# First-layer latent attention: ordering of the Pool engine's constant set-up, and the host layout of the padded value up-projection

A Trainium2 kernel in raw Bass, reviewed for correctness before it was run.

## The reference

~~~python
import numpy as np
import jax
import jax.numpy as jnp
def _softmax(x, axis=-1):
    return jax.nn.softmax(x, axis=axis)
def _gelu(x):
    return jax.nn.gelu(x, approximate=True)
def _silu(x):
    return jax.nn.silu(x)
def _sigmoid(x):
    return jax.nn.sigmoid(x)
def _layernorm(x, axis=-1, eps=1e-05):
    m = jnp.mean(x, axis=axis, keepdims=True)
    v = jnp.var(x, axis=axis, keepdims=True)
    return (x - m) / jnp.sqrt(v + eps)
def _scatter_add(tgt, idx, src, axis=0):
    return tgt.at[idx].add(src)
def _segment_sum(src, seg, n):
    return jax.ops.segment_sum(src, seg, n)
kernel_name = 'mk_macaron_d2_jaxref_r8_3435a4'
def setup_inputs(seed: int=0):
    np.random.seed(seed)
    _w = jnp.asarray
    def _L0_attn_setup():
        import jax, jax.numpy as jnp
        import numpy as np
        D_MODEL, N_HEADS, N_KV, HEAD_DIM, D_LAT = (128, 8, 2, 128, 32)
        N_REP = N_HEADS // N_KV
        B, T = (2, 256)
        key = jax.random.key(seed)
        ks = jax.random.split(key, 8)
        s = lambda fan_in: 1.0 / np.sqrt(fan_in)
        return {'x': jax.random.normal(ks[0], (B, T, D_MODEL), jnp.float32), 'wq': jax.random.normal(ks[1], (D_MODEL, N_HEADS * HEAD_DIM), jnp.float32) * s(D_MODEL), 'wk_down': jax.random.normal(ks[2], (D_MODEL, N_KV * D_LAT), jnp.float32) * s(D_MODEL), 'wv_down': jax.random.normal(ks[3], (D_MODEL, N_KV * D_LAT), jnp.float32) * s(D_MODEL), 'wk_up': jax.random.normal(ks[4], (D_LAT, HEAD_DIM), jnp.float32) * s(D_LAT), 'wv_up': jax.random.normal(ks[5], (D_LAT, HEAD_DIM), jnp.float32) * s(D_LAT), 'wo': jax.random.normal(ks[6], (N_HEADS * HEAD_DIM, D_MODEL), jnp.float32) * s(N_HEADS * HEAD_DIM)}
    _L0_attn_in = _L0_attn_setup()
    def _L0_ffn_setup():
        import jax, jax.numpy as jnp
        import numpy as np
        B, T, D, E = (4, 128, 128, 8)
        HD = 4 * D
        key = jax.random.key(seed)
        k1, k2, k3, k4 = jax.random.split(key, 4)
        std = 0.5 * D ** (-0.5)
        bound = 3.0 ** 0.5 * std
        x = jax.random.normal(k1, (B, T, D), dtype=jnp.float32)
        router_w = jax.random.normal(k2, (E, D), dtype=jnp.float32) * 0.02
        expert_fc = jax.random.uniform(k3, (E, D, HD), dtype=jnp.float32, minval=-bound, maxval=bound)
        expert_proj = jax.random.normal(k4, (E, D, HD), dtype=jnp.float32) * 0.02
        return {'x': x, 'router_w': router_w, 'expert_fc': expert_fc, 'expert_proj': expert_proj}
    _L0_ffn_in = _L0_ffn_setup()
    def _L1_attn_setup():
        import jax, jax.numpy as jnp
        import numpy as np
        H = 16
        G = 4
        THETA = 10000.0
        def _rope(x, cos, sin):
            x0 = x[..., ::2]
            x1 = x[..., 1::2]
            r0 = x0 * cos - x1 * sin
            r1 = x0 * sin + x1 * cos
            return jnp.stack([r0, r1], axis=-1).reshape(x.shape)
        key = jax.random.key(seed)
        ks = jax.random.split(key, 5)
        B, S, D = (2, 256, 128)
        return {'x': jax.random.normal(ks[0], (B, S, D), jnp.float32), 'Wq': jax.random.normal(ks[1], (D, D), jnp.float32) * 0.02, 'Wk': jax.random.normal(ks[2], (D, D // G), jnp.float32) * 0.02, 'Wv': jax.random.normal(ks[3], (D, D // G), jnp.float32) * 0.02, 'Wo': jax.random.normal(ks[4], (D, D), jnp.float32) * 0.02}
    _L1_attn_in = _L1_attn_setup()
    def _L1_ffn_setup():
        import jax, jax.numpy as jnp
        import numpy as np
        TOPK = 4
        key = jax.random.key(seed)
        ks = jax.random.split(key, 9)
        B, T, D = (4, 256, 128)
        E, H = (32, 128)
        HS = H * TOPK
        s = lambda k, shape, fan: jax.random.normal(k, shape, dtype=jnp.float32) / np.sqrt(fan)
        return {'x': jax.random.normal(ks[0], (B, T, D), dtype=jnp.float32), 'router_w': s(ks[1], (E, D), D), 'router_bias': jnp.zeros((E,), dtype=jnp.float32), 'gate_w': s(ks[2], (E, H, D), D), 'up_w': s(ks[3], (E, H, D), D), 'down_w': s(ks[4], (E, D, H), H), 'sgate_w': s(ks[5], (HS, D), D), 'sup_w': s(ks[6], (HS, D), D), 'sdown_w': s(ks[7], (D, HS), HS)}
    _L1_ffn_in = _L1_ffn_setup()
    _d = {'L0_attn_x': _L0_attn_in['x'], 'L0_attn_wq': _L0_attn_in['wq'], 'L0_attn_wk_down': _L0_attn_in['wk_down'], 'L0_attn_wv_down': _L0_attn_in['wv_down'], 'L0_attn_wk_up': _L0_attn_in['wk_up'], 'L0_attn_wv_up': _L0_attn_in['wv_up'], 'L0_attn_wo': _L0_attn_in['wo'], 'L0_ffn_router_w': _L0_ffn_in['router_w'], 'L0_ffn_expert_fc': _L0_ffn_in['expert_fc'], 'L0_ffn_expert_proj': _L0_ffn_in['expert_proj'], 'L1_attn_Wq': _L1_attn_in['Wq'], 'L1_attn_Wk': _L1_attn_in['Wk'], 'L1_attn_Wv': _L1_attn_in['Wv'], 'L1_attn_Wo': _L1_attn_in['Wo'], 'L1_ffn_router_w': _L1_ffn_in['router_w'], 'L1_ffn_router_bias': _L1_ffn_in['router_bias'], 'L1_ffn_gate_w': _L1_ffn_in['gate_w'], 'L1_ffn_up_w': _L1_ffn_in['up_w'], 'L1_ffn_down_w': _L1_ffn_in['down_w'], 'L1_ffn_sgate_w': _L1_ffn_in['sgate_w'], 'L1_ffn_sup_w': _L1_ffn_in['sup_w'], 'L1_ffn_sdown_w': _L1_ffn_in['sdown_w']}
    _x0 = _d['L0_attn_x']
    _d['L0_attn_x'] = jax.random.normal(jax.random.fold_in(jax.random.key(seed), 1), (16, 256, 128), dtype=_x0.dtype)
    del _x0
    return _d
def reference(L0_attn_x, L0_attn_wq, L0_attn_wk_down, L0_attn_wv_down, L0_attn_wk_up, L0_attn_wv_up, L0_attn_wo, L0_ffn_router_w, L0_ffn_expert_fc, L0_ffn_expert_proj, L1_attn_Wq, L1_attn_Wk, L1_attn_Wv, L1_attn_Wo, L1_ffn_router_w, L1_ffn_router_bias, L1_ffn_gate_w, L1_ffn_up_w, L1_ffn_down_w, L1_ffn_sgate_w, L1_ffn_sup_w, L1_ffn_sdown_w):
    def _L0_attn_ref(x, wq, wk_down, wv_down, wk_up, wv_up, wo):
        import jax, jax.numpy as jnp
        import numpy as np
        D_MODEL, N_HEADS, N_KV, HEAD_DIM, D_LAT = (128, 8, 2, 128, 32)
        N_REP = N_HEADS // N_KV
        B, T = (2, 256)
        Bq, Tq, _ = x.shape
        scale = HEAD_DIM ** (-0.5)
        q = (x @ wq).reshape(Bq, Tq, N_KV, N_REP, HEAD_DIM)
        k_lat = (x @ wk_down).reshape(Bq, Tq, N_KV, D_LAT)
        v_lat = (x @ wv_down).reshape(Bq, Tq, N_KV, D_LAT)
        k = jnp.einsum('bkhl,ld->bkhd', k_lat, wk_up)
        v = jnp.einsum('bkhl,ld->bkhd', v_lat, wv_up)
        scores = jnp.einsum('bqhrd,bkhd->bhrqk', q, k) * scale
        causal = jnp.tril(jnp.ones((Tq, Tq), dtype=bool))
        scores = jnp.where(causal, scores, jnp.finfo(scores.dtype).min)
        probs = jax.nn.softmax(scores, axis=-1)
        y = jnp.einsum('bhrqk,bkhd->bqhrd', probs, v)
        y = y.reshape(Bq, Tq, N_HEADS * HEAD_DIM)
        return y @ wo
    def _L0_ffn_ref(x, router_w, expert_fc, expert_proj):
        import jax, jax.numpy as jnp
        import numpy as np
        B, T, D, E = (4, 128, 128, 8)
        HD = 4 * D
        logits = jnp.einsum('btd,ed->bte', x, router_w)
        probs = jax.nn.softmax(logits, axis=-1)
        expert_ids = jnp.argmax(probs, axis=-1)
        mask = jax.nn.one_hot(expert_ids, E, dtype=x.dtype)
        h = jnp.einsum('btd,edh->ebth', x, expert_fc)
        h = jnp.square(jax.nn.relu(h))
        out_e = jnp.einsum('ebth,edh->ebtd', h, expert_proj)
        output = jnp.einsum('ebtd,bte->btd', out_e, mask)
        return output
    def _L1_attn_ref(x, Wq, Wk, Wv, Wo):
        import jax, jax.numpy as jnp
        import numpy as np
        H = 16
        G = 4
        THETA = 10000.0
        def _rope(x, cos, sin):
            x0 = x[..., ::2]
            x1 = x[..., 1::2]
            r0 = x0 * cos - x1 * sin
            r1 = x0 * sin + x1 * cos
            return jnp.stack([r0, r1], axis=-1).reshape(x.shape)
        B, S, D = x.shape
        hd = D // H
        Hkv = H // G
        q = x @ Wq
        k = x @ Wk
        v = x @ Wv
        k = jnp.repeat(k.reshape(B, S, Hkv, hd), G, axis=2)
        v = jnp.repeat(v.reshape(B, S, Hkv, hd), G, axis=2)
        inv = 1.0 / THETA ** (jnp.arange(0, D, 2, dtype=jnp.float32) / D)
        ang = jnp.arange(S, dtype=jnp.float32)[:, None] * inv[None, :]
        q = _rope(q, jnp.cos(ang)[None], jnp.sin(ang)[None])
        angk = ang[:, :hd // 2]
        k = _rope(k, jnp.cos(angk)[None, :, None, :], jnp.sin(angk)[None, :, None, :])
        q = q.reshape(B, S, H, hd).transpose(0, 2, 1, 3)
        k = k.transpose(0, 2, 1, 3)
        v = v.transpose(0, 2, 1, 3)
        scores = jnp.einsum('bhqd,bhkd->bhqk', q, k) / jnp.sqrt(jnp.float32(D))
        p = jax.nn.softmax(scores, axis=-1)
        o = jnp.einsum('bhqk,bhkd->bhqd', p, v)
        o = o.transpose(0, 2, 1, 3).reshape(B, S, D)
        return o @ Wo
    def _L1_ffn_ref(x, router_w, router_bias, gate_w, up_w, down_w, sgate_w, sup_w, sdown_w):
        import jax, jax.numpy as jnp
        import numpy as np
        TOPK = 4
        B, T, D = x.shape
        flat = x.reshape(B * T, D)
        logits = flat.astype(jnp.float32) @ router_w.T + router_bias
        scores = jax.nn.softmax(logits, axis=-1)
        topk_scores, topk_idx = jax.lax.top_k(scores, TOPK)
        topk_scores = topk_scores / jnp.clip(topk_scores.sum(axis=-1, keepdims=True), 1e-12, None)
        h = jax.nn.silu(jnp.einsum('nd,ehd->neh', flat, gate_w)) * jnp.einsum('nd,ehd->neh', flat, up_w)
        expert_out = jnp.einsum('neh,edh->ned', h, down_w)
        sel = jnp.take_along_axis(expert_out, topk_idx[:, :, None], axis=1)
        out = (sel * topk_scores.astype(flat.dtype)[:, :, None]).sum(axis=1)
        out = out + jax.nn.silu(flat @ sgate_w.T) * (flat @ sup_w.T) @ sdown_w.T
        return out.reshape(B, T, D)
    x = L0_attn_x
    x = x + 0.5 * _L0_ffn_ref(_layernorm(x, axis=-1), L0_ffn_router_w, L0_ffn_expert_fc, L0_ffn_expert_proj)
    x = x + _L0_attn_ref(_layernorm(x, axis=-1), L0_attn_wq, L0_attn_wk_down, L0_attn_wv_down, L0_attn_wk_up, L0_attn_wv_up, L0_attn_wo)
    x = x + 0.5 * _L0_ffn_ref(_layernorm(x, axis=-1), L0_ffn_router_w, L0_ffn_expert_fc, L0_ffn_expert_proj)
    x = x + 0.5 * _L1_ffn_ref(_layernorm(x, axis=-1), L1_ffn_router_w, L1_ffn_router_bias, L1_ffn_gate_w, L1_ffn_up_w, L1_ffn_down_w, L1_ffn_sgate_w, L1_ffn_sup_w, L1_ffn_sdown_w)
    x = x + _L1_attn_ref(_layernorm(x, axis=-1), L1_attn_Wq, L1_attn_Wk, L1_attn_Wv, L1_attn_Wo)
    x = x + 0.5 * _L1_ffn_ref(_layernorm(x, axis=-1), L1_ffn_router_w, L1_ffn_router_bias, L1_ffn_gate_w, L1_ffn_up_w, L1_ffn_down_w, L1_ffn_sgate_w, L1_ffn_sup_w, L1_ffn_sdown_w)
    return x
_drawn_inputs = setup_inputs
def setup_inputs(seed=0):
    import zlib
    import numpy as np
    out = dict(_drawn_inputs(seed))
    spreads = {'L1_ffn_router_bias': (0.0, 0.1)}
    factors = {'L1_attn_Wq': 8.0, 'L1_attn_Wk': 8.0, 'L1_attn_Wv': 7.826, 'L1_attn_Wo': 6.846}
    for name, (base, spread) in spreads.items():
        noise = np.random.default_rng([zlib.crc32(name.encode()), seed]).standard_normal(out[name].shape)
        drawn = base * np.exp(spread * noise) if base else spread * noise
        out[name] = jnp.asarray(drawn.astype(out[name].dtype))
    for name, factor in factors.items():
        out[name] = (out[name] * factor).astype(out[name].dtype)
    return out
~~~

## The kernel before

This version failed with a data race:

~~~text
RaceCondition: Serialization hazard (Pool instruction with Q7 core 6 writing SBUF partitions 96-111 then Pool instruction with Q7 core 0 writing SBUF partitions 96-111): the earlier instruction is Pool instruction #83 and engine Pool is only synchronized with Pool instructions through #81 when the current instruction issues; two Q7 cores both reading, or both writing, the same 16 SBUF partitions at the same time can corrupt data and hang the Pool engine (seen on trn2 hardware). Make the Pool engine wait for the earlier instruction's completion before it issues the current one.
Earlier instruction:
I-1379 :  PL TensorScalarAffineSelect out=[dt.bfloat16@AREA_set+20480:[[30720, 128], [1, 512]]] in=[R[Pool_val_-246811958_1380], dt.float32@AREA_set+6144:[[15360, 128], [1, 512]]] base=0 pattern=[[0, 4], [1, 128]] channel_multiplier=-1 compare_op=AluOpType.is_ge fill_value=nan  update:S[attn0_constants]++1
Current instruction:
I-1382 :  PL Memset out=[dt.float16@XH_set+786432:[[8192, 1], [1, 8192]]] mode=Const constant=29696  update:S[attn0_constants]++1
~~~

Parts that the change does not touch are left out, as marked.

~~~python
import numpy as np
import concourse.bass as bass
from concourse import mybir
from contextlib import ExitStack
F32, F16, BF16, I32, U32 = (mybir.dt.float32, mybir.dt.float16, mybir.dt.bfloat16, mybir.dt.int32,
                            mybir.dt.uint32)
ALU = mybir.AluOpType
ACT = mybir.ActivationFunctionType
AX = mybir.AxisListType
P = 128
D = 128
TOKENS = 4096
NT = TOKENS // P
GT = 4
NG = NT // GT
GC = GT * P
EPS = 1e-5
SX, SW, SP = 2.0 ** 8, 2.0 ** 8, 2.0 ** 10
LOGSP = 10 * float(np.log(2.0))
ROUND = 2.0 ** 23
RSQRT_SEED = float(0x5f3759df)
class Moe:
# ... lines 23 to 35 left out
AREA_WORDS = 15360
SC = 4
HEADS, KV, LAT = 8, 2, 32
BATCH = 16
UNITS = BATCH * KV
ZERO_PIECES = {"top1": 1, "top4": 24}
PHASES = ["moe0", "attn0", "moe0", "moe1", "attn1", "moe1"]
# ... lines 43 to 64 left out
def build(nc, a, out, phases=None):
    phases = phases or PHASES
    ctx = ExitStack()
    with ctx:
        def sb(name, shape, dt):
            return ctx.enter_context(nc.sbuf_tensor(name, shape, dt))
        def signal(name):
            return Signal(ctx.enter_context(nc.semaphore(name)))
        X = sb("X", [P, NT * D], F32)
        XH = sb("XH", [P, NT * 2 * D], F16)
        XT = sb("XT", [P, NG * 2 * GC], F16)
        XH4 = XH[:, :].rearrange("p (t h d) -> p t h d", h=2, d=D)
        FC = [sb(f"FC{i}", [P, L0.E * 512], F16) for i in range(2)]
        PJ = [sb(f"PJ{i}", [P, L0.E * 512], F16) for i in range(2)]
        WG = [sb(f"WG{i}", [P, L1.E * P], F16) for i in range(2)]
        WU = [sb(f"WU{i}", [P, L1.E * P], F16) for i in range(2)]
        WD = [sb(f"WD{i}", [P, L1.E * P], F16) for i in range(2)]
        SG = [sb(f"SG{i}", [P, SC * P], F16) for i in range(2)]
        SU = [sb(f"SU{i}", [P, SC * P], F16) for i in range(2)]
        SD = [sb(f"SD{i}", [P, SC * D], F16) for i in range(2)]
        RW = {L.tag: [sb(f"RW{L.tag}{i}", [P, L.E], F16) for i in range(2)] for L in (L0, L1)}
        BIAS = sb("BIAS", [P, L1.E], F32)
        IDH = sb("IDH", [P, P], F16)
        IDF = sb("IDF", [P, P], F32)
        TRI = sb("TRI", [P, P], F16)
        ONES = sb("ONES", [P, P], F16)
        IOTAE = sb("IOTAE", [P, L1.E], F32)
        IOTAB = sb("IOTAB", [P, 1], F32)
        STAT = sb("STAT", [P, NT, 6], F32)
        MEAN, VAR, TMPS, RSTD, ZSUM = (sb(n, [P, NT], F32) for n in ("MEAN", "VAR", "TMPS", "RSTD", "ZSUM"))
        HVAR = sb("HVAR", [P, NT], F32)
        HALFNEG = sb("HALFNEG", [P, NT], F32)
        M8 = sb("M8", [P, NT, 8], F32)
        I8 = sb("I8", [P, NT, 8], U32)
        IF = sb("IF", [P, NT, 8], F32)
        CNT = sb("CNT", [P, L1.E + 1], F32)
        NBE, BEND, ADJ, CMP = (sb(n, [P, L1.E], F32) for n in ("NBE", "BEND", "ADJ", "CMP"))
        SPARE = sb("SPARE", [P, 1], F32)
        BEX = sb("BEX", [P, 1], F32)
        BTAB = sb("BTAB", [1, 2 * P], I32)
        DST = sb("DST", [P, NT * 4], F32)
        DSI = [sb(f"DSI{i}", [P, NT * 4], I32) for i in range(3)]
        ROW = sb("ROW", [P, NT * 4], I32)
        W4 = sb("W4", [P, NT, 4], F32)
        ZERO = sb("ZERO", [P, GT * 2 * D], F16)
        AREA = sb("AREA", [P, AREA_WORDS], F32)
# ... lines 111 to 125 left out
        LNT = area([2, GC], F32, 0)
        LG = area([L1.E * NT], F32)
        EX = area([L1.ET], F32)
        OH = [area([L1.ET], F16) for _ in range(4)]
        MH = area([L1.ET], F16)
        CUM = area([L1.ET], F32)
        SLOT = area([L1.ET], F32)
        PICK = area([L1.ET], F32)
        XG = area([4, 4 * 2 * D], F16, 0)
        XTB = area([2, 4 * 2 * P], F16)
        HA = area([1024], F32)
        HF = area([2, 1024], F32)
        HH = [area([2, 2048], F16) for _ in range(2)]
        YS = area([2, 4 * D], F32)
        YG = area([2, GT * 4 * D], F32)
        QS = area([3, 2048], F16, 0)
        PF = area([2, 1536], F32)
        PB0 = [area([2, 1536], F16) for _ in range(2)]
        AQ = [area([KV * P], F16) for _ in range(2)]
        WVO = [area([KV * D], F16) for _ in range(2)]
        WK = [area([KV * 96], F16) for _ in range(2)]
        WV = [area([KV * LAT], F16) for _ in range(2)]
        MASK = area([512], BF16)
        MASKT = area([512], BF16)
        IDB = area([P], BF16)
        MT = area([2, 256], F16)
# ... lines 152 to 156 left out
        OHL = [area([256], F16) for _ in range(2)]
        OTB0 = area([512], F16)
        VP0 = area([NT, KV * 65], F16)
        QHL = area([2, 1024], F16)
        KS = XH[:, :].rearrange("p (b v k) -> p b v k", v=KV, k=256)
        WST0 = PF[:, :, :].rearrange("p a b -> p (a b)")
        WQT, WOH, WKS, WVS, WUK, WUV = (WST0[:, c:c + n] for c, n in (
            (0, 1024), (1024, 1024), (2048, 192), (2240, 64), (2304, 32), (2336, 512)))
        MASKF = PB0[0][:, :, :].rearrange("p a b -> p (a b)")[:, 0:1024].bitcast(F32)
        AW = [area([352], F16, 0), area([352], F16)]
        AO = [area([D], F16) for _ in range(2)]
        COS, SIN = (area([2, 160], F32) for _ in range(2))
        LNSP = area([1], F32)
        RT = area([2, 160], F32)
        RF = area([2, 160], F32)
        QP = [area([16, 32], F16) for _ in range(4)]
        KP = area([4, 2, 32], F16)
        KT = area([4, 2, 2 * P], F16)
        VP = area([NT, 68], F16)
        QT1, QT2 = (area([2, 512], F16) for _ in range(2))
        MX = area([2, 16], F32)
        PF1 = area([4, 1024], F32)
        PB1 = [area([4, 1024], F16) for _ in range(2)]
        OS = area([16 * 17], F32)
        ON = area([16, 8], F32)
        RC = area([16], F32)
        ONB = [area([P], F16) for _ in range(2)]
        OTB = area([2 * P], F16)
        WST = PF1[:, 0, 0:352 + P]
        STG = area([3, 2048], F32, 7680)
        PS = ctx.enter_context(nc.psum_tensor("PS", [P, 8, 512], F32))
        def banks(b, n=1):
            return PS[:, b:b + n, :].rearrange("p b c -> p (b c)")
        query_rows = nc.dram_tensor("query_rows", [2, 2, P, KV * 256], F16, kind="Internal").ap()
        for L in (L0, L1):
            L.xs = [nc.dram_tensor(f"slots_{L.tag}_{q}", [L.part_blocks * P, 2 * D], F16, kind="Internal").ap()
                    for q in range(L.parts)]
            L.ys = [nc.dram_tensor(f"results_{L.tag}_{q}", [L.part_blocks * P, D], F32, kind="Internal").ap()
# ... lines 195 to 197 left out
        w_hi, w_lo = signal("weights_hi"), signal("weights_lo")
        zeros, filled = signal("zeros_ready"), {L.tag: signal("slots_zeroed_" + L.tag) for L in (L0, L1)}
        cst_step, consts = signal("constant_steps"), signal("constants_ready")
        written = signal("output_written")
# ... lines 202 to 227 left out
        FIRST = 1
        CONSTS = 5
# ... lines 230 to 233 left out
        def setup_sync(sp):
# ... lines 235 to 237 left out
            for n, (src, hi, lo, m) in enumerate(splits):
# ... lines 239 to 241 left out
                if n == 2:
                    sp.wait_ge(*zeros.at(1))
                    zero_slots(sp, L0)
            sp.wait_ge(*w_lo.at(len(splits)))
# ... lines 246 to 378 left out
        LN_COUNTS = {ln_stat: NT, ln_norm: NG, ln_hi: NG, ln_lo: NG, ln_tr: NG, ln_xt: NG}
# ... lines 380 to 398 left out
        def route_part(dve, L, q, link):
            E, K, ET, TQ = L.E, L.K, L.ET, L.tiles
# ... lines 401 to 519 left out
        TAIL = [([0], []), ([1], [2]), ([3], [4]), ([5], [])]
        TAIL_END = [6, 7]
# ... lines 522 to 635 left out
        def blocks_sync(sp, L):
            sp.wait_ge(*rt_step.at(route_steps(L)))
            sp.wait_ge(*dp_sent[0].at(16 * L.tiles * L.K))
            XC, YC = L.J * 2 * D, L.J * D
# ... lines 640 to 736 left out
        def blocks_scalar(act, L):
            HCOL, YCOL = L.J * L.HC * P, L.J * D
# ... lines 739 to 763 left out
        def blocks_vector(dve, L, last):
            HCOL, XCOL = L.J * L.HC * P, L.J * 2 * P
# ... lines 766 to 801 left out
        def combine_pool(pool, L):
            GK = GT * L.K
# ... lines 804 to 885 left out
                ln_center(dve, NG - 1)
                ln_rest(dve, NG - 1)
        def combine_scalar(act, k):
            ln_base(k)
            for g in range(0, NG, 2):
                for n in (g, g + 1):
                    ln_half(act, n)
                for n in (g, g + 1):
                    ln_copy(act, n)
        def combine_tensor(pe, k, L):
            ln_base(k)
            for g in range(0, NG, 2):
                for n in (g, g + 1):
                    ln_transpose(pe, n)
                if L:
                    for n in (g, g + 1):
                        ln_logits(pe, L, n)
        bl_st = [bl_st, signal("block_stored1")]
        (b_w, b_cst, b_whi, b_wlo, b_pstep, b_proj, b_rope, b_vhi, b_vlo, b_pack, b_ktr, b_kt, b_q1tr, b_q1,
         b_m, b_q2tr, b_q2, b_oc, b_on, b_ohi, b_olo, b_otr, b_ot, b_y, b_oadd, b_nstep, b_rstep, b_s, b_max, b_st,
         b_exp, b_phi, b_plo, b_pv) = (signal("attn1_" + n) for n in (
             "weights", "constants", "weights_hi", "weights_lo", "pack_steps", "projected", "rotated",
             "v_hi", "v_lo", "packed", "k_transposed", "k_copied", "q_transposed", "q_copied", "max_written",
             "q_max_transposed", "q_max_copied", "values_copied", "values_normed", "values_hi", "values_lo",
             "values_transposed", "values_t_copied", "output", "added", "norm_steps", "rotation_steps",
             "scores_by_query", "max", "scores_by_key", "exp", "p_hi", "p_lo0", "values"))
        b_pack_k = signal("attn1_k_packed")
        b_plo = [b_plo, signal("attn1_p_lo1")]
        (a_w, a_cst, a_prod, a_whi, a_wlo, a_k, a_khi, a_klo, a_v, a_vhi, a_vlo, a_q, a_qhi, a_qlo, a_s, a_max,
         a_s0, a_max0, a_nm, a_mt, a_mc, a_st, a_ex, a_phi, a_plo, a_pv, a_rc, a_on, a_ohi, a_olo, a_ot, a_oc,
         a_out, a_add) = (signal("attn0_" + n) for n in (
             "weights", "constants", "weight_products", "weights_hi", "weights_lo", "k_products", "k_hi", "k_lo",
             "v_products", "v_hi", "v_lo", "q_products", "q_hi", "q_lo", "scores_upper", "max_upper",
             "scores_lower", "max_lower", "max_scaled", "max_transposed", "max_copied", "scores_by_key", "exp",
             "p_hi", "p_lo", "values", "sums_inverted", "values_normed", "values_hi", "values_lo",
             "values_transposed", "values_t_copied", "projected", "added"))
        a_qw = [signal(f"attn0_q_written{u}") for u in range(2)]
        a_qr = [signal(f"attn0_q_read{u}") for u in range(3)]
        a_mr = [signal(f"attn0_max_row{u}") for u in range(2)]
        SCALE0 = float(P) ** -0.5 / (SX * SX)
        def exists(u):
            return 0 <= u < UNITS
        def q_batch(t, back):
            b, odd = divmod(t + 6 - back, 2)
            return b if not odd and 2 <= b < BATCH else None
        def attn0_slots():
            return range(-2, UNITS + 4)
        def xt_batch(b, h):
            at = b // 2 * 2 * GC + h * GC + b % 2 * 256
            return XT[:, at:at + 256]
        def queries(u):
            return QS[:, u // 2 % 3, :].rearrange("p (h q) -> p h q", q=256)[:, u % 2 * 4:u % 2 * 4 + 4, :]
        def attn0_weights_sync(sp):
            for dst, name in ((WQT, "wqT"), (WOH, "woh"), (WKS, "wkd"), (WVS, "wvd"), (WUK, "wkuT"), (WUV, "wvuP")):
                sp.dma_start(dst, a[name]).then_inc(a_w.sem, 16)
        def attn0_weights_tensor(pe):
            pe.wait_ge(*a_w.at(96))
            for h in range(HEADS):
                nc.tensor.matmul(banks(2)[:, h * LAT:(h + 1) * LAT], WQT[:, h * D:(h + 1) * D], WUK, start=True,
                                 stop=True)
            for h in range(HEADS):
                kv, r = divmod(h, HEADS // KV)
                ins = nc.tensor.matmul(banks(3)[:, kv * D:(kv + 1) * D], WUV[:, r * P:(r + 1) * P],
                                       WOH[:, h * D:(h + 1) * D], start=r == 0, stop=r == HEADS // KV - 1)
            ins.then_inc(a_prod.sem, 1)
        def attn0_weights():
            return ((AQ, banks(2)[:, 0:KV * P]), (WVO, banks(3)[:, 0:KV * D]), (WK, WKS), (WV, WVS))
        def attn0_weights_scalar(act):
            act.wait_ge(*a_prod.at(1))
            for w, src in attn0_weights():
                nc.scalar.activation(w[0], src, ACT.Copy, scale=SW).then_inc(a_whi.sem, 1)
        def attn0_weights_vector(dve):
            for n, (w, src) in enumerate(attn0_weights()):
                dve.wait_ge(*a_whi.at(n + 1))
                nc.vector.scalar_tensor_tensor(out=w[1], in0=src, scalar=SW, in1=w[0], op0=ALU.mult,
                                               op1=ALU.subtract).then_inc(a_wlo.sem, 1)
        def attn0_sync(sp):
            def q_write(b):
                sp.wait_ge(*a_qlo.at(b + 1))
                if b >= 2:
                    sp.wait_ge(*a_qr[(b - 2) % 3].at(96 * ((b - 2) // 3 + 1)))
                sp.dma_start(query_rows[b % 2].rearrange("h p c -> p h c"),
                             QHL[:, b % 2, :].rearrange("p (h c) -> p h c", h=2)).then_inc(a_qw[b % 2].sem, 16)
            def q_read(b):
                sp.wait_ge(*a_qw[b % 2].at(16 * (b // 2 + 1)))
                if b >= 3:
                    sp.wait_ge(*a_st.at(2 * b - 4))
                for n, h in enumerate((0, 0, 1)):
                    src = query_rows[b % 2, h].rearrange("(r l) (v q) -> v l r q", l=LAT, v=KV)
                    for kv in range(KV):
                        sp.dma_start(queries(2 * b + kv)[n * LAT:(n + 1) * LAT], src[kv]
                                     ).then_inc(a_qr[b % 3].sem, 16)
            def max_row(u):
                sp.wait_ge(*a_mc.at(u + 1))
                for r in range(4):
                    sp.dma_start(queries(u)[96:97, r, :], MT[r:r + 1, u % 2, :]).then_inc(a_mr[u % 2].sem, 16)
            for b in range(2):
                q_write(b)
                q_read(b)
            for t in attn0_slots():
                if q_batch(t, 2) is not None:
                    q_read(q_batch(t, 2))
                if exists(t + 1):
                    max_row(t + 1)
                if q_batch(t, 1) is not None:
                    q_write(q_batch(t, 1))
                if 0 <= t < ZERO_PIECES["top4"]:
                    zero_slots(sp, L1, ZERO_PIECES["top4"], t, t + 1)
        def attn0_pool(pool):
            pool.wait_ge(*ln_xt.at(NG))
            nc.gpsimd.memset(VP0.rearrange("p t (v c) -> p (t v) c", c=65)[:, :, LAT], 1.0).then_inc(a_cst.sem, 1)
            nc.gpsimd.memset(LNSP0, LOGSP).then_inc(a_cst.sem, 1)
            nc.gpsimd.tensor_copy(IDB[:, :], IDF[:, :]).then_inc(a_cst.sem, 1)
            nc.gpsimd.memset(MASKF, 0.0).then_inc(a_cst.sem, 1)
            pool.wait_ge(*a_cst.at(4))
            for m, sign in ((MASK, 1), (MASKT, -1)):
                nc.gpsimd.affine_select(out=m.rearrange("p (r c) -> p r c", c=P),
                                        in_=MASKF.rearrange("p (r c) -> p r c", c=P), compare_op=ALU.is_ge,
                                        fill=-1e30, base=0, pattern=[[0, 4], [-sign, P]], channel_multiplier=sign
                                        ).then_inc(a_cst.sem, 1)
            nc.gpsimd.memset(XH[96:97, :], MSCALE).then_inc(a_cst.sem, 1)
            for u in range(UNITS):
                pool.wait_ge(*a_phi.at(u + 1))
                wait(pool, a_pv, u - 1)
                nc.gpsimd.tensor_tensor(PB0[1][:, u % 2, :], PF[:, u % 2, :], PB0[0][:, u % 2, :], ALU.subtract
                                        ).then_inc(a_plo.sem, 1)
        def attn0_tensor(pe):
            pe.wait_ge(*a_wlo.at(4))
            pe.wait_ge(*ln_xt.at(NG))
            def q_product(b):
                for kv in range(KV):
                    ins = product3(banks(7)[:, kv * 256:(kv + 1) * 256], [w[:, kv * P:(kv + 1) * P] for w in AQ],
                                   [xt_batch(b, h) for h in range(2)])
                ins.then_inc(a_q.sem, 1)
            def kv_products(b):
                wait(pe, a_klo, b - 3)
                for kv in range(KV):
                    ins = product3(banks(b % 4)[0:96, kv * 256:(kv + 1) * 256],
                                   [w[:, kv * 96:(kv + 1) * 96] for w in WK], [xt_batch(b, h) for h in range(2)])
                ins.then_inc(a_k.sem, 1)
                if b % 4 == 0:
                    wait(pe, a_vlo, b // 4 - 1)
                for j in range(2):
                    n = b % 4 * 2 + j
                    ins = product3(banks(4 + b // 4 % 2)[:, n * 64:(n + 1) * 64],
                                   [xt_batch(b, h)[:, j * P:(j + 1) * P] for h in range(2)], WV)
                if b % 4 == 3:
                    ins.then_inc(a_v.sem, 1)
            def upper(u):
                b, kv = divmod(u, 2)
                if kv == 0:
                    pe.wait_ge(*a_qr[b % 3].at(96 * (b // 3 + 1)))
                q = queries(u)
                for i in (1, 0):
                    wait(pe, a_max0 if i == 0 else a_max, u)
                    for r in range(2):
                        nc.tensor.matmul(banks(i)[:, r * 256:(r + 1) * 256], q[0:96, 2 * i + r, P:2 * P],
                                         KS[0:96, b, kv, :], start=r == 0, stop=False, skip_group_check=True)
                    ins = nc.tensor.matmul(banks(i).rearrange("p (r k) -> p r k", k=256)[:, :, P:2 * P], IDB[:, :],
                                           MASK[:, 0:256].rearrange("p (r k) -> p r k", k=P), start=False, stop=True,
                                           skip_group_check=True)
                ins.then_inc(a_s.sem, 1)
            def lower(u):
                b, kv = divmod(u, 2)
                wait(pe, a_max, u + 1)
                q = queries(u)
                for r in range(4):
                    nc.tensor.matmul(banks(0)[:, r * P:(r + 1) * P], q[0:96, r, 0:P], KS[0:96, b, kv, 0:P],
                                     start=r == 0, stop=False, skip_group_check=True)
                nc.tensor.matmul(banks(0), IDB[:, :], MASK[:, :], start=False, stop=True, skip_group_check=True
                                 ).then_inc(a_s0.sem, 1)
            def max_turned(u):
                wait(pe, a_nm, u + 1)
                wait(pe, a_oc, u - 4)
                for q in range(2):
                    ins = nc.tensor.transpose(banks(6).bitcast(F16)[0:4, 512 + q * P:512 + (q + 1) * P],
                                              NM0[:, u % 2, q * 4:(q + 1) * 4], IDH[:, :])
                ins.then_inc(a_mt.sem, 1)
            def by_key(u):
                b, kv = divmod(u, 2)
                pe.wait_ge(*a_mr[u % 2].at(64 * (u // 2 + 1)))
                wait(pe, a_ex, u)
                q = queries(u)
                k = [KS[0:97, b, kv, n * P:(n + 1) * P] for n in range(2)]
                for i in range(2):
                    nc.tensor.matmul(banks(2 + i), k[0], q[0:97, 2 * i:2 * i + 2, :], start=True, stop=False)
                    nc.tensor.matmul(banks(2 + i).rearrange("p (r q) -> p r q", q=256)[:, :, 0:P], IDB[:, :],
                                     MASKT[:, 0:256].rearrange("p (r q) -> p r q", q=P), start=False, stop=True)
                nc.tensor.matmul(banks(4), k[1], q[0:97, :, P:2 * P], start=True, stop=False)
                nc.tensor.matmul(banks(4), IDB[:, :], MASKT[:, :], start=False, stop=True).then_inc(a_st.sem, 1)
            def values(u):
                b, kv = divmod(u, 2)
                wait(pe, a_plo, u + 1)
                wait(pe, a_on, u)
                for q in range(2):
                    for r in range(4):
                        o = (q * 4 + r) * 33
                        for k in range(q + 1):
                            at = 1024 + r * P if k else r * 256 + q * P
                            p = [PB0[n][:, u % 2, at:at + P] for n in range(2)]
                            v = VP0[:, 2 * b + k, kv * 65:(kv + 1) * 65]
                            nc.tensor.matmul(banks(5)[:, o:o + 33], p[0], v[:, 0:33], start=k == 0, stop=False)
                            nc.tensor.matmul(banks(5)[:, o:o + 32], p[0], v[:, 33:65], start=False, stop=False)
                            ins = nc.tensor.matmul(banks(5)[:, o:o + 33], p[1], v[:, 0:33], start=False, stop=k == q)
                ins.then_inc(a_pv.sem, 1)
            def values_turned(u):
                wait(pe, a_olo, u + 1)
                wait(pe, a_mc, min(u + 5, UNITS))
                for n in range(2):
                    for q in range(2):
                        at = (n * 2 + q) * P
                        ins = nc.tensor.transpose(banks(6).bitcast(F16)[:, at:at + P], OHL[n][:, q * P:(q + 1) * P],
                                                  IDH[:, :])
                ins.then_inc(a_ot.sem, 1)
            def project(u, sent):
                wait(pe, a_oc, u + 1)
                wait(pe, a_add, u)
                wait(pe, a_qlo, sent)
                kv = u % 2
                for q in range(2):
                    ins = product3(banks(7)[:, q * D:(q + 1) * D],
                                   [OTB0[:, (n * 2 + q) * P:(n * 2 + q + 1) * P] for n in range(2)],
                                   [w[:, kv * D:(kv + 1) * D] for w in WVO])
                ins.then_inc(a_out.sem, 1)
            q_product(0)
            for b in range(BATCH):
                kv_products(b)
                if b == 7:
                    pe.wait_ge(*a_qlo.at(1))
                    q_product(1)
            pe.wait_ge(*a_klo.at(BATCH))
            pe.wait_ge(*a_vlo.at(BATCH // 4))
            pe.wait_ge(*a_cst.at(7))
            sent = 2
            for t in attn0_slots():
                if exists(t + 2):
                    upper(t + 2)
                if exists(t + 1):
                    max_turned(t + 1)
                if exists(t):
                    by_key(t)
# ... lines 1127 to 1139 left out
        def attn0_scalar(act):
# ... lines 1141 to 1148 left out
            def v_hi(n):
                act.wait_ge(*a_v.at(n + 1))
                v = VP0[:, n * 8:(n + 1) * 8, :].rearrange("p t (v c) -> p (t v) c", c=65)
                nc.scalar.activation(v[:, :, 0:LAT], banks(4 + n % 2).rearrange("p (t c) -> p t c", c=LAT), ACT.Copy,
                                     scale=1.0 / SW).then_inc(a_vhi.sem, 1)
            def values_hi(u):
# ... lines 1155 to 1188 left out
        def attn0_vector(dve, last):
# ... lines 1190 to 1200 left out
            def v_lo(n):
                dve.wait_ge(*a_vhi.at(n + 1))
                v = VP0[:, n * 8:(n + 1) * 8, :].rearrange("p t (v c) -> p (t v) c", c=65)
                nc.vector.scalar_tensor_tensor(out=v[:, :, 33:65],
                                               in0=banks(4 + n % 2).rearrange("p (t c) -> p t c", c=LAT),
                                               scalar=1.0 / SW, in1=v[:, :, 0:LAT], op0=ALU.mult, op1=ALU.subtract
                                               ).then_inc(a_vlo.sem, 1)
            def max_upper(u):
# ... lines 1209 to 1220 left out
            def norm(u):
                dve.wait_ge(*a_pv.at(u + 1))
                wait(dve, a_on, u)
                o = banks(5)[:, 0:264].rearrange("p (h c) -> p h c", c=33)
                nc.vector.reciprocal(RC0[:, :], o[:, :, LAT]).then_inc(a_rc.sem, 1)
                dve.wait_ge(*a_rc.at(u + 1))
                wait(dve, a_olo, u)
                nc.vector.tensor_tensor(ON0.rearrange("p (h c) -> p h c", c=LAT), o[:, :, 0:LAT],
                                        RC0[:, :].unsqueeze(2).to_broadcast([P, 8, LAT]), ALU.mult
                                        ).then_inc(a_on.sem, 1)
            def values_lo(u):
# ... lines 1232 to 1256 left out
            for t in attn0_slots():
# ... lines 1258 to 1269 left out
                if exists(t - 3):
                    values_copy(t - 3)
        ATTN0_COUNTS = {a_w: 96, a_cst: 7, a_prod: 1, a_whi: 4, a_wlo: 4, a_v: BATCH // 4, a_vhi: BATCH // 4,
                        a_vlo: BATCH // 4}
        ATTN0_COUNTS.update({s: BATCH for s in (a_k, a_khi, a_klo, a_q, a_qhi, a_qlo)})
# ... lines 1275 to 1279 left out
        MSCALE = 2.0 ** 14
# ... lines 1281 to 1647 left out
            sp.dma_start(out.rearrange("(t p) d -> p t d", p=P),
                         X[:, :].rearrange("p (t d) -> p t d", d=D)).then_inc(written.sem, 16)
            sp.wait_ge(*written.at(16))
        @block.gpsimd
        def _(pool):
            setup_pool(pool)
            def run(ph, ready, n, nxt):
                if ph in ("moe0", "moe1"):
                    L = L0 if ph == "moe0" else L1
                    dispatch_pool(pool, L)
                    combine_pool(pool, L)
                if ph == "attn0":
                    attn0_pool(pool)
                if ph == "attn1":
                    attn1_pool(pool)
            each_phase(run)
        @block.scalar
        def _(act):
            split_scalar(act, 0, FIRST)
            def run(ph, ready, n, nxt):
                if ready:
                    for s, c in ready:
                        act.wait_ge(s, c)
                    ln_scalar(act)
                k = n + 1 if nxt else None
                if ph in ("moe0", "moe1"):
                    L = L0 if ph == "moe0" else L1
                    route_scalar(act, L)
                if n == 0:
                    split_scalar(act, FIRST, len(splits))
                if ph in ("moe0", "moe1"):
                    if L is L1:
                        act.wait_ge(*rt_row.at(L.parts))
                        shared_scalar(act, 0)
                    blocks_scalar(act, L)
                    if L is L1:
                        shared_scalar(act, 1, k)
                    else:
                        if nxt == "attn0":
                            attn0_weights_scalar(act)
                        combine_scalar(act, k)
                if ph == "attn0":
                    attn0_scalar(act)
                if ph == "attn1":
                    attn1_scalar(act)
            each_phase(run)
        @block.vector
        def _(dve):
            nc.vector.memset(ZERO[:, :], 0.0).then_inc(zeros.sem, 1)
            split_vector(dve, 0, FIRST)
            norm_link = Chain(dve, ln_step)
            def run(ph, ready, n, nxt):
                if ready:
                    for s, c in ready:
                        dve.wait_ge(s, c)
                    ln_vector(dve, n == 0, norm_link)
                k = n + 1 if nxt else None
                if ph in ("moe0", "moe1"):
                    L = L0 if ph == "moe0" else L1
                    route_vector(dve, L)
                if n == 0:
                    split_vector(dve, FIRST, len(splits))
                if ph in ("moe0", "moe1"):
                    if L is L1:
                        shared_vector(dve)
                    blocks_vector(dve, L, not nxt)
                    if nxt == "attn0":
                        attn0_weights_vector(dve)
                    combine_vector(dve, L, k, norm_link)
                if ph == "attn0":
                    attn0_vector(dve, not nxt)
                if ph == "attn1":
                    attn1_vector(dve, not nxt)
            each_phase(run)
        @block.tensor
        def _(pe):
            for L in (L0, L1):
                L.regs = [[pe.alloc_register(f"{L.tag}_expert{u}_{j}") for j in range(L.J)] for u in range(4)]
            def run(ph, ready, n, nxt):
                layers = {"moe0": L0, "moe1": L1}
                if ready:
                    pe.wait_ge(*consts.at(CONSTS))
                    for s, c in ready:
                        pe.wait_ge(s, c)
                    ln_tensor(pe, layers.get(ph))
                k = n + 1 if nxt else None
                if ph in ("moe0", "moe1"):
                    L = L0 if ph == "moe0" else L1
                    route_tensor(pe, L)
                    if L is L1:
                        shared_tensor(pe, 0)
                    blocks_tensor(pe, L)
                    if L is L1:
                        shared_tensor(pe, 1, k)
                    else:
                        if nxt == "attn0":
                            attn0_weights_tensor(pe)
                        combine_tensor(pe, k, layers.get(nxt))
                if ph == "attn0":
                    attn0_tensor(pe)
                if ph == "attn1":
                    attn1_tensor(pe)
            each_phase(run)
INS = ["x", "fc", "pj", "rw0", "wg", "wu", "wd", "sg", "su", "sd", "rw1", "bias", "wqT", "woh", "wkd", "wvd", "wkuT", "wvuP",
       "aqkv", "awo", "acos", "asin"]
def query_order(x):
    return x.reshape(-1, 2, 2, 2, 2, 8).transpose(0, 1, 3, 2, 4, 5).reshape(x.shape)
def rotation():
    inv = (1.0 / np.float32(10000.0) ** (np.arange(0, D, 2, dtype=np.float32) / np.float32(D))).astype(np.float32)
    ang = np.arange(256, dtype=np.float32)[:, None] * inv[None, :]
    ang = np.concatenate([ang] + [ang[:, :4]] * 4, 1)
    cos = np.repeat(np.cos(ang), 2, 1)
    sin = np.stack([-np.sin(ang), np.sin(ang)], -1).reshape(256, 160)
    return [np.ascontiguousarray(np.concatenate([query_order(x[:, :D]), x[:, D:]], 1).astype(np.float32)
                                 .reshape(2, P, 160).transpose(1, 0, 2)) for x in (cos, sin)]
def layout(v):
    def c(x):
        return np.ascontiguousarray(x)
    def swapped(w):
        return w.reshape(D, -1, 2)[:, :, ::-1].reshape(w.shape)
    aq, ak, av = (np.asarray(v["L1_attn_W" + n]) for n in "qkv")
    aq = query_order(aq)
    cos, sin = rotation()
    fc, pj = v["L0_ffn_expert_fc"], v["L0_ffn_expert_proj"]
    return {
        "x": c(np.asarray(v["L0_attn_x"]).reshape(TOKENS, D)),
        "fc": c(np.asarray(fc).transpose(1, 0, 2).reshape(D, -1)),
        "pj": c(np.asarray(pj).reshape(8, D, 4, P).transpose(3, 0, 2, 1).reshape(P, -1)),
        "rw0": c(np.asarray(v["L0_ffn_router_w"]).T),
        "wg": c(np.asarray(v["L1_ffn_gate_w"]).transpose(2, 0, 1).reshape(D, -1)),
        "wu": c(np.asarray(v["L1_ffn_up_w"]).transpose(2, 0, 1).reshape(D, -1)),
        "wd": c(np.asarray(v["L1_ffn_down_w"]).transpose(2, 0, 1).reshape(P, -1)),
        "sg": c(np.asarray(v["L1_ffn_sgate_w"]).T),
        "su": c(np.asarray(v["L1_ffn_sup_w"]).T),
        "sd": c(np.asarray(v["L1_ffn_sdown_w"]).reshape(D, 4, P).transpose(2, 1, 0).reshape(P, -1)),
        "rw1": c(np.asarray(v["L1_ffn_router_w"]).T),
        "bias": c(np.broadcast_to(np.asarray(v["L1_ffn_router_bias"]), (P, 32))),
        "wqT": c(np.asarray(v["L0_attn_wq"]).reshape(D, HEADS, P).transpose(2, 1, 0).reshape(P, -1)),
        "woh": c(np.asarray(v["L0_attn_wo"]).reshape(HEADS, P, D).transpose(1, 0, 2).reshape(P, -1)),
        "wkd": c(np.asarray(v["L0_attn_wk_down"]).reshape(D, KV, 1, LAT).repeat(3, 2).reshape(D, -1)),
        "wvd": c(np.asarray(v["L0_attn_wv_down"])),
        "aqkv": c(np.concatenate([aq, ak, swapped(aq), swapped(ak), av], 1)),
        "awo": c(np.asarray(v["L1_attn_Wo"])),
        "acos": cos,
        "asin": sin,
        "wkuT": c(np.asarray(v["L0_attn_wk_up"]).T),
        "wvuP": c(np.einsum("lh,rs->hrsl", np.asarray(v["L0_attn_wv_up"]), np.eye(4, dtype=np.float32)).reshape(P, -1)),
    }
def kernel(**inputs):
    import concourse.bacc as bacc
    from concourse.bass_utils import run_bass_kernel_spmd
    nc = bacc.Bacc("TRN2", target_bir_lowering=False, num_devices=1)
    laid = layout(inputs)
    arrays = {f"in_{n}": laid[n] for n in INS}
    aps = {n: nc.dram_tensor(f"in_{n}", laid[n].shape, F32, kind="ExternalInput").ap() for n in INS}
    out = nc.dram_tensor("out", (TOKENS, D), F32, kind="ExternalOutput").ap()
    build(nc, aps, out)
    r = run_bass_kernel_spmd(nc, [arrays], core_ids=[0])
    return r.results[0]["out"].reshape(16, 256, 128)
~~~

## The change

The Pool engine prepares the constants of the first attention phase: the ones column of the values, the exp bias, a bf16 identity, two causal masks, and a row of `MSCALE` in partition 96 of the keys that lets the matmul subtract the row maximum. The one-partition memset now follows a wait for both mask instructions, so two Q7 cores never write the same 16 partitions together. On the host, the block-padded value up-projection `wvuP` is built by placing `wv_up.T` into zeros instead of by an einsum with an identity.

~~~diff
--- before.py
+++ after.py
@@ -1002,8 +1002,9 @@
                 nc.gpsimd.affine_select(out=m.rearrange("p (r c) -> p r c", c=P),
                                         in_=MASKF.rearrange("p (r c) -> p r c", c=P), compare_op=ALU.is_ge,
                                         fill=-1e30, base=0, pattern=[[0, 4], [-sign, P]], channel_multiplier=sign
                                         ).then_inc(a_cst.sem, 1)
+            pool.wait_ge(*a_cst.at(6))
             nc.gpsimd.memset(XH[96:97, :], MSCALE).then_inc(a_cst.sem, 1)
             for u in range(UNITS):
                 pool.wait_ge(*a_phi.at(u + 1))
                 wait(pool, a_pv, u - 1)
@@ -1764,8 +1765,13 @@
     def c(x):
         return np.ascontiguousarray(x)
     def swapped(w):
         return w.reshape(D, -1, 2)[:, :, ::-1].reshape(w.shape)
+    def padded(w):
+        x = np.zeros((P, 4, 4, LAT), np.float32)
+        for r in range(4):
+            x[:, r, r] = w
+        return x.reshape(P, -1)
     aq, ak, av = (np.asarray(v["L1_attn_W" + n]) for n in "qkv")
     aq = query_order(aq)
     cos, sin = rotation()
     fc, pj = v["L0_ffn_expert_fc"], v["L0_ffn_expert_proj"]
@@ -1790,9 +1796,9 @@
         "awo": c(np.asarray(v["L1_attn_Wo"])),
         "acos": cos,
         "asin": sin,
         "wkuT": c(np.asarray(v["L0_attn_wk_up"]).T),
-        "wvuP": c(np.einsum("lh,rs->hrsl", np.asarray(v["L0_attn_wv_up"]), np.eye(4, dtype=np.float32)).reshape(P, -1)),
+        "wvuP": padded(np.asarray(v["L0_attn_wv_up"]).T),
     }
 def kernel(**inputs):
     import concourse.bacc as bacc
     from concourse.bass_utils import run_bass_kernel_spmd
~~~

## The check

The check is the build for the chip, then a run in the instruction-level simulator with its race detector on. The run must end, and the outputs must be finite and agree with the reference within bounds. The ways it can end:

A. it passes
B. a data race: two accesses to the same memory (SBUF, PSUM or DRAM) that nothing orders, a PSUM bank conflict among them
C. a semaphore race: a wait that different increments can meet, or an increment or clear that is not ordered with a wait and can change what the wait sees
D. deadlock or hang: instructions wait on each other for ever, whether the build finds the cycle, the simulator stops, or the run times out
E. NaN or inf turns up in an output or on the way
F. wrong values: finite, but they differ from the reference by more than the check allows
G. a read of memory that was never written or still holds another tile's data, or an access out of bounds
H. the build refuses the kernel: no space, an operand or instruction that the hardware rules do not allow, or a check of the builder such as low-precision accumulation
I. the chip stops the program with an error

## The review, before the run

**The reported hazard.** Pool increments `a_cst` in this order: VP0 ones (1), LNSP0 (2), IDB (3), MASKF (4), MASK (5), MASKT (6), XH row 96 (7). The new `pool.wait_ge(*a_cst.at(6))` can only be met when both `affine_select`s have completed, because increment 7 comes from the instruction behind the wait. Everything before the memset covers 128 partitions, so each core stays on its own slice. Only the memset on `XH[96:97, :]` runs on a different core. The Trainium skill's GPSIMD page says consecutive Pool instructions are no barrier between cores, and a semaphore wait is the remedy it gives.

**The other side of the memset.** The next Pool instruction is the 128-partition `tensor_tensor` into PB0[1], where core 6 writes partitions 96-111 again. It waits on `a_phi.at(u + 1)`. For u=0 that follows the exp, which follows `a_st`, which PE raises only after `pe.wait_ge(*a_cst.at(7))`. The memset is therefore ordered, if the detector carries order across engines.

**Counts.** `a_cst` still totals 7, as in `ATTN0_COUNTS` and the PE wait. The wait at 4, the wait at 6 and the PE wait at 7 can each be met by one set of increments only.

**Aliases.**
- MASKF lies in PB0[0]. Its readers finish before increment 7, so before the first p_hi write.
- WST0 lies in PF. PE waits for `a_wlo.at(4)` before any scores, so the exp into PF comes later.
- KS is XH. Pool and PE wait for `ln_xt.at(NG)`. The keys use rows 0-95 and the memset uses row 96.

**wvuP.** The old array was `wv_up[l,h] * eye[r,s]` at [h,r,s,l]. The new one sets `x[:, r, r] = wv_up.T` in zeros of shape (128,4,4,32). The values, the float32 dtype, the contiguity and the (128,512) shape are the same. The four accumulating matmuls into bank 3 still give row (r,l) its own head.

**Query DMAs.** One `q_read` gives 6×16 = 96, which matches `a_qr`. Ring slot b%3 is reused after `a_st.at(2*b - 4)`, which covers units through 2b-5, the last of batch b-3. `q_write(b)` waits for the reads of b-2. SP slot 2b-4 needs PE slot 2b-5, whose max row SP sent earlier, so there is no cycle.

**Max rows.** Four DMAs give 64 per unit on `a_mr[u%2]`. Unit u+2 cannot send before `by_key(u)` has passed its wait, because `max_turned(u+2)` follows it on PE. The increments do not mix.

**PSUM.**
- Banks 0 and 1 alternate through `a_max` and `a_max0`, and banks 2-4 are guarded by `a_ex`.
- Bank 5 is guarded by `a_on`.
- Bank 6 is shared by the max and value transposes. `a_oc` at u-4 and `a_mc` at u+5 keep these apart if `values_turned(t-3)` runs in slot t, which matches the DVE `values_copy(t-3)`.
- Bank 7 takes `a_add` and `a_qlo`.
- In `upper`, r=1 has start=False on columns whose bits r=0 cleared, so it overwrites.

**Numerics.** With scores near 11 in standard deviation times 2^16, a maximum of a few million over 2^14 is a few hundred in fp16. Its rounding shifts the exponent by about 0.003, common to numerator and sum, and cancels. The masks have the right signs: p-c≥0 by query, c-p≥0 by key. The -1e30 fill stays finite in bf16 and fp32.

**Least trust.** The last run stopped at the start of this phase, so the steady loop after it is not shown to have run under the detector. The DVE and ACT bodies (max scaling, exp, the WAR waits on PF and QHL) and the later attention's Pool code are not shown. Another unordered pair or a scale slip there would appear only now. VP0 is also written by Pool without order against ACT and DVE, though on disjoint columns: 32 on Pool against 0-31 and 33-64 of each 65.

The visible waits are consistent, and the fix closes the reported pair on both sides.

A 0.62, B 0.15, C 0.03, D 0.03, E 0.03, F 0.09, G 0.02, H 0.02, I 0.01

Forecast: A.

## The result

The version failed with a data race.

~~~text
PsumBankConflict: PSUM bank conflict (core 0): PE WRITE(PS) and the earlier Activation READ(PS) both use PSUM bank 6, partitions 0-31, and nothing orders them: the earlier instruction is Activation instruction #147 and engine PE is only synchronized with Activation instructions through #146. Two engines may not access one 2048-byte PSUM bank within the same 32-partition quadrant at the same time, reads included and whether or not their bytes overlap (here partitions 0-3 on Activation and 0-3 on PE): the bank is one single-ported RAM per partition and the hardware does not arbitrate. On trn2 the NEFF runs to completion and NRT reports TRAINIUM_NC_ERROR_TYPE_PSUM_COLLISION (NRT_EXEC_COMPLETED_WITH_ERR, code 1004), a colliding read can return corrupted data and a colliding Activation or DVE write is mostly dropped; measured for every pairing of a PE write, an Activation read or write and a DVE read or write in one block, clean across quadrants and across banks. Order the two with a semaphore wait, or put them on different banks. (neuron-cc's scheduler fences such pairs, in a pass concourse does not run; Tile serializes the accesses to each PSUM bank.)
Prior Instruction I-4056 : ACT Activation wait:S[attn0_max_transposed]>=1 out=[dt.float16@AREA_set+21120:[[30720, 4], [1, 256]]] in=[dt.float16@PS_set+6656:[[8192, 4], [1, 256]], 0, 1, 0] func=ActivationFunctionType.Copy  update:S[attn0_max_copied]++1
Current Instruction I-14717 :  PE Matmult wait:S[attn0_max_scaled]>=2 out=[dt.float16@PS_set+6656:[[8192, 4], [1, 128]]] in=[dt.float16@IDH_set:[[128, 128], [1, 128]], dt.float16@AREA_set+21640:[[30720, 128], [1, 4]]] start_tensor_calc=True stop_tensor_calc=True is_transpose=True tile_size=(128, 32) tile_position=(0, 0) 
~~~

## The repair

A later version passed the same check. Against the failing version:

~~~diff
--- before.py
+++ after.py
@@ -1052,18 +1052,19 @@
                 q = queries(u)
                 for r in range(4):
                     nc.tensor.matmul(banks(0)[:, r * P:(r + 1) * P], q[0:96, r, 0:P], KS[0:96, b, kv, 0:P],
                                      start=r == 0, stop=False, skip_group_check=True)
                 nc.tensor.matmul(banks(0), IDB[:, :], MASK[:, :], start=False, stop=True, skip_group_check=True
                                  ).then_inc(a_s0.sem, 1)
             def max_turned(u):
                 wait(pe, a_nm, u + 1)
                 wait(pe, a_oc, u - 4)
+                wait(pe, a_mc, u)
                 for q in range(2):
                     ins = nc.tensor.transpose(banks(6).bitcast(F16)[0:4, 512 + q * P:512 + (q + 1) * P],
                                               NM0[:, u % 2, q * 4:(q + 1) * 4], IDH[:, :])
                 ins.then_inc(a_mt.sem, 1)
             def by_key(u):
                 b, kv = divmod(u, 2)
                 pe.wait_ge(*a_mr[u % 2].at(64 * (u // 2 + 1)))
                 wait(pe, a_ex, u)
                 q = queries(u)
~~~

## Why

**The fault.** `max_turned(u)` transposes the scaled maxima of unit u into `banks(6).bitcast(F16)[0:4, 512 + q * P:512 + (q + 1) * P]`. No `u` appears in that address, so every unit writes the same 256 fp16 columns of bank 6, partitions 0-3. Each result is then read out on Activation, which increments `a_mc` ("max_copied"). Before unit u overwrites the place, the copy of unit u-1 must have finished. That needs `a_mc` at u, and `max_turned` has only these waits:

- `wait(pe, a_nm, u + 1)`: the input has been scaled.
- `wait(pe, a_oc, u - 4)`: the copies of transposed values.

**The message.** The PE instruction waits for `attn0_max_scaled` >= 2, so u + 1 = 2 and it belongs to unit 1. The Activation instruction waits for `attn0_max_transposed` >= 1 and increments `attn0_max_copied`, so it is the copy of unit 0. Both start at `PS_set+6656`. In fp16 elements that is 6 × 1024 + 512, exactly the address above. So the two share bytes as well as a bank. PE was ordered after Activation #146, and the copy is #147.

**Why nothing else orders them.** In slot t, PE runs `upper(t + 2)`, `max_turned(t + 1)`, `by_key(t)`. `by_key(0)` would bring the order: it waits for `a_mr`, whose DMAs SP issues only after `sp.wait_ge(*a_mc.at(u + 1))`. But it stands behind `max_turned(1)` in slot 0. In general, the latest `by_key` ahead of `max_turned(u)` on PE is `by_key(u-2)`, which proves `a_mc` >= u-1. That is one copy short.

From unit 5 on, another path covers the gap. The `a_oc` wait at u-4 means the values of unit u-5 have been transposed. `values_turned(u-5)` itself waited on PE for `a_mc` at min(u-5+5, UNITS), which is u. For units 1 to 4 the `a_oc` target is -3 to 0, so it demands nothing. Of the waits printed, none protects these four start-up units. The report names the first of them; for the other three the printed waits leave the same gap, which was not reported separately.

**Not caused by the change.** The edit does not touch `max_turned`. The previous run stopped at the `XH` memset. PE waits for `a_cst` at 7, which that memset completes, before its steady loop, so this pair could be reached only once that hazard was gone. The new `pool.wait_ge(*a_cst.at(6))` did its work. `padded` is host layout and plays no part.

**The repair.** The one added line, `wait(pe, a_mc, u)`, makes PE wait until u copies are complete before it writes unit u. For unit 1 that is `a_mc` >= 1, the increment of the very Activation instruction in the message. It is a cure: it orders the write after the read for every unit, and so settles both the bank conflict and the overwrite of bytes not yet copied. From unit 5 on it repeats an order that already holds. It cannot wait for itself: the copy of unit u-1 needs `a_mt` from `max_turned(u-1)`, which is earlier on PE. The version with this line passed, and its diff shows no other line.

**Not settled.** The body of `wait` and the Activation code are in lines left out. That a target of zero or less waits for nothing is inferred from calls such as `wait(pe, a_oc, u - 4)` and from the reported instruction, which lists only the `attn0_max_scaled` wait. What Activation #146 was is not shown.

## On a chip

It could do harm on a chip: the Trainium skill's PSUM page reports that a PE write and a ScalarE read overlapping in one bank and quadrant raise `PSUM_COLLISION` (status 1004), and that colliding readers mostly get wrong data. Here the write also hits the bytes being copied, so a copy that ran late would take unit 1's maxima for unit 0's. Whether the two would really meet in time on hardware was not run.

## The review in hindsight

The forecast was A, and the miss lies in printed code. The gap is in the bank 6 item: "Bank 6 is shared by the max and value transposes. `a_oc` at u-4 and `a_mc` at u+5 keep these apart". That holds for max transposes against value transposes, but the item stops there and does not test one max transpose against the copy of the one before. The destination in `max_turned` has no `u % 2`, so the pair that needed a test was `max_turned(u)` against the copy of u-1. Putting u = 1 into the two waits gives `a_nm` at 2 and `a_oc` at -3, and neither speaks of the copy of unit 0's maxima.

The fact needed was already in the review: for the max rows it noted that `max_turned(u+2)` follows `by_key(u)` on PE. The same order puts `max_turned(u+1)` ahead of `by_key(u)`, so the proof of the copy arrives one unit late. The paragraph "Least trust" placed the danger chiefly in bodies not shown.

It was right about the `XH` memset, which the run got past, about `wvuP`, and in warning that the steady loop had not yet been shown to run under the detector.

## What to carry to other kernels

For every PSUM place that a loop writes without a buffer index, or with one that stays in the same bank and quadrant, look for the wait that says the previous trip's reader is done, and check it apart from the waits that guard other users of the bank. Put the first trips into every wait with a lag: `u - 4` demands nothing for u up to 4, so an order that comes through it holds only later. When a repair clears a race early in a phase, treat the code behind it as not yet checked, since the detector stopped there.
